# A change to a kernel

A Trainium2 kernel in raw Bass. Each change is traced through the code before it is run; then its result is given, and at the end why.

## The inputs

From the reference program:

~~~python
kernel_name = 'mk_gnn_ffn_d4_gnn_r8_7d5bf0'
~~~

The reference program's inputs, by name, type and shape:

~~~text
x: float32 [384, 1024]
src: int32 [12672]
dst: int32 [12672]
edge_type_5: int32 [12672]
edge_weight: float32 [12672]
L0_gnn_edge_type_weights: float32 [4]
L0_gnn_wq: float32 [1024, 1024]
L0_gnn_bq: float32 [1024]
L0_gnn_wk: float32 [1024, 1024]
L0_gnn_bk: float32 [1024]
L0_gnn_wv: float32 [1024, 1024]
L0_gnn_bv: float32 [1024]
L0_gnn_wiq: float32 [1024, 1024]
L0_gnn_biq: float32 [1024]
L0_gnn_wik: float32 [1024, 1024]
L0_gnn_bik: float32 [1024]
L0_gnn_wiv: float32 [1024, 1024]
L0_gnn_biv: float32 [1024]
L0_gnn_wo: float32 [1024, 1024]
L0_gnn_bo: float32 [1024]
L0_ffn_weight: float32 [1024, 1024]
L0_ffn_bias: float32 [1024]
L1_gnn_W1: float32 [1024, 512]
L1_gnn_b1: float32 [512]
L1_gnn_Wg: float32 [4, 1024, 1]
L1_gnn_bg: float32 [4, 1]
L1_ffn_gate_w: float32 [1024, 8]
L1_ffn_c_fc: float32 [8, 1024, 4096]
L1_ffn_fc_bias: float32 [8, 1, 4096]
L1_ffn_c_proj: float32 [8, 4096, 1024]
L1_ffn_proj_bias: float32 [8, 1, 1024]
L2_gnn_W: float32 [1024, 1024]
L2_gnn_b: float32 [1024]
L2_ffn_W_r: float32 [1024, 1024]
L2_ffn_W_k: float32 [1024, 1024]
L2_ffn_W_v: float32 [1024, 1024]
L2_ffn_mu_r: float32 [1024]
L2_ffn_mu_k: float32 [1024]
L3_gnn_W: float32 [1024, 1024]
L3_gnn_b: float32 [1024]
L3_ffn_Wr: float32 [1024, 8]
L3_ffn_br: float32 [8]
L3_ffn_W_up: float32 [4, 1024, 2730]
L3_ffn_b_up: float32 [4, 2730]
L3_ffn_W_down: float32 [8, 2730, 1024]
L3_ffn_b_down: float32 [8, 1024]
~~~

## The kernel

This version passes the check below. Parts that the changes do not touch are left out, as marked.

~~~python
import numpy as np
import concourse.bass as bass
from concourse import mybir
F32 = mybir.dt.float32
F32R = mybir.dt.float32r
BF16 = mybir.dt.bfloat16
F16 = mybir.dt.float16
I32 = mybir.dt.int32
ALU = mybir.AluOpType
ACT = mybir.ActivationFunctionType
AX = mybir.AxisListType
P = 128
N = 384
NT = N // P
D = 1024
KT = D // P
HALF = 512
E = 12672
ET = E // P
HEADS, HD = 16, 64
EXPERTS, CAP, HID = 8, 120, 4096
# ... lines 22 to 33 stand in the diff
SQ = 4
# ... lines 35 to 49 left out
    at, ends = 0, {}
# ... lines 51 to 57 left out
class Tally:
    def __init__(self, stages):
        self.start, at = {}, 0
# ... lines 61 to 64 left out
    def after(self, name, n=None):
        return self.start[name + ".end"] if n is None else self.start[name] + n
# ... lines 67 to 74 stand in the diff
        at = (sbuf_at[0] + 31) // 32 * 32
        sbuf_at[0] = at + nbytes
        return at
    def place(name, at, shape, dt):
        return nc.alloc_sbuf_tensor_at(name, shape, dt, offset=at)
    def new(name, shape, dt):
        size = 2 if dt in (BF16, F16) else 4
        return place(name, region(int(np.prod(shape[1:])) * size), shape, dt)
# ... lines 83 to 85 left out
    XR = region(12288)
    x = place("x_res", XR, [P, NT, D], F32)
    att_mask = place("att_mask", XR, [P, NT, N], F32)
    wq_t = [place(f"wq_t{i}", XR + 4608 + 2048 * i, [P, HALF], F32) for i in range(3)]
    counts = new("counts", [P, NT, N], F32)
    ident = new("ident", [P, P], F32)
    ones = new("ones", [P, P], F32)
    before = new("before", [P, P], F32)
# ... lines 94 to 96 left out
    node_iota = new("node_iota", [P, N], F16)
# ... lines 98 to 108 left out
    src_f = new("src_f", [P, ET], F32)
# ... lines 110 to 130 left out
    sml = {n: new("sml_" + n, [P, NT, EXPERTS], F32)
           for n in ("logit", "t1", "t2", "oh1", "oh2", "rank", "keep", "prob")}
# ... lines 133 to 139 stand in the diff
    WF = region(32768)
    assert sbuf_at[0] <= nc.sbuf_usable_end, (sbuf_at[0], nc.sbuf_usable_end)
    xn = place("xn", F0, [P, NT, D], F32)
    pair_hi = [place(f"pair_hi{i}", PA[i], [P, KT, N], F32R) for i in range(3)]
    pair_lo = [place(f"pair_lo{i}", PB[i], [P, KT, N], F32R) for i in range(3)]
# ... lines 145 to 150 left out
    key_f = place("key_f", PA[2] + 2048, [P, ET], F32)
# ... lines 152 to 154 left out
    key_diag = [place(f"key_diag{i}", PA[2] + 4096 + 1536 * i, [P, N], F32) for i in range(3)]
# ... lines 156 to 166 left out
    att_s = [place(f"att_s{i}", PB[0] + 4608 * i, [P, NT, N], F32) for i in range(2)]
    att_t = [place(f"att_t{i}", PB[2] + 4608 * i, [P, NT, N], F32) for i in range(2)]
# ... lines 169 to 177 stand in the diff
    gnn = place("gnn", PA[2], [P, NT, HALF], F32)
    g_c = place("g_c", PB[2], [P, NT, N], F32)
# ... lines 180 to 191 left out
    y_sb = place("y_sb", PA[2] + 8192, [P, D], F32)
# ... lines 193 to 196 left out
    give_t = place("give_t", PB[0] + 8192, [P, N], F32)
    ct = place("ct", WF + 24576, [P, NT, N], F32)
    h2 = place("h2", PA[1], [P, NT, D], F32)
    mix_a = [place(f"mix_a{i}", PA[2] + 1536 * i, [P, N], F32) for i in range(2)]
    mix_b = [place(f"mix_b{i}", PA[2] + 3072 + 1536 * i, [P, N], F32) for i in range(2)]
    mix_hi = [pair_hi[0], pair_hi[1]]
# ... lines 203 to 209 left out
    ohr_src = [place(f"ohr_src{i}", PA[2] + 1536 * i, [P, N], F32R) for i in range(3)]
    ohr_hi = [place(f"ohr_hi{i}", PA[2] + 4608 + 1536 * i, [P, N], F32R) for i in range(3)]
    ohr_lo = [place(f"ohr_lo{i}", PB[2] + 1536 * i, [P, N], F32R) for i in range(3)]
    ew_hi = new("ew_hi", [P, ET], F32R)
# ... lines 214 to 220 stand in the diff
    bank = [nc.alloc_psum_tensor(f"bank{i}", [P, HALF], F32) for i in range(8)]
    S = {}
    def sem(name):
        if name not in S:
            S[name] = nc.alloc_semaphore(name)
        return S[name]
# ... lines 227 to 230 left out
    in_small, x_in, wf_in = sem("in_small"), sem("x_in"), sem("wf_in")
    act_evac, dve_evac = sem("act_evac"), sem("dve_evac")
    var_ready, std_ready, xn_ready = sem("var_ready"), sem("std_ready"), sem("xn_ready")
    pe_bank = sem("pe_bank")
# ... lines 235 to 243 stand in the diff
        n = u // 2
        act.wait_ge(raw_full[n % RAW], 16 * (n // RAW + 1) + it * (16 * per // 2 // RAW))
        if u >= SPL:
            act.wait_ge(unit_used, u - SPL + 1 + it * per)
        act.activation(w_hi[u % SPL][:], raw[n % RAW][:, u % 2, :], ACT.Copy).then_inc(hi_done, 1)
    def split_lo(dve, u, it=0, per=0):
# ... lines 250 to 256 left out
    def mm2(pe, o, lh, ll, r, start, stop):
        pe.matmul(o, lh, r, start=start, stop=False)
# ... lines 259 to 264 stand in the diff
        t_end = [MOE_END[("U", j + 1)] for j in range(HCH - 1)] + [MOE_END[("D", HCH - 3)]]
        def sem(self, n):
            return sem("moe_" + n)
# ... lines 268 to 278 left out
        name, chunks, units, blocks, end = "ffn3", 6, FFN3_UNITS, FFN3_BLOCKS, FFN3_END
        w, sw, per, gb, func = P, P // 2, 2, (0, 3), ACT.Silu
        t_end = [FFN3_END[("U", j + 1)] for j in range(5)] + [FFN3_END[("D", 3)]]
        def sem(self, n):
            return sem("f3_" + n)
# ... lines 284 to 301 left out
    moe, ffn3 = Moe(), Ffn3()
    moe.xe_hi, moe.xe_lo = xe_hi, xe_lo
    ffn3.xe_hi, ffn3.xe_lo = x3_hi, x3_lo
    @block.sync
    def _(sp):
        def load(n, dst, src, it=0, per=0, inc=16):
            if n >= RAW:
                sp.wait_ge(lo_done, 2 * (n - RAW) + 2 + it * 2 * per)
            sp.dma_start(dst, src).then_inc(raw_full[n % RAW], inc)
        def square(name, w):
            v = w.rearrange("(a k p) (h n) -> h a p k n", p=P, k=4, n=HALF)
            for i in range(SQ):
# ... lines 314 to 319 stand in the diff
        sp.dma_start(wf[:], a["wf"].rearrange("(t p) c -> p t c", p=P)).then_inc(wf_in, 16)
# ... lines 321 to 323 left out
        for i in range(2):
# ... lines 325 to 330 stand in the diff
        fc_v = a["c_fc"].rearrange("e (a k p) (h n) -> e h a p k n", p=P, k=4, n=HALF)
# ... lines 332 to 345 left out
        sp.dma_start(proj_b[:], a["pb"]).then_inc(sem("pb_in"), 16)
        sp.dma_start(down_b[:], a["bd"]).then_inc(sem("bd_in"), 16)
# ... lines 348 to 395 left out
    def _(pool):
        pool.memset(ident[:], 0.0).then_inc(sem("pool_set"), 1)
        pool.memset(ones[:], 1.0).then_inc(sem("pool_set"), 1)
        pool.memset(ones_bf[:], 1.0).then_inc(sem("pool_set"), 1)
        pool.memset(row_sel[:], 0.0).then_inc(sem("pool_set"), 1)
        pool.memset(zeros_bf[:], 0.0).then_inc(consts, 1)
        pool.wait_ge(sem("pool_set"), 4)
        pool.affine_select(out=ident[:], in_=ident[:], compare_op=ALU.not_equal, fill=1.0, base=0,
                           pattern=[[-1, P]], channel_multiplier=1).then_inc(consts, 1)
        pool.affine_select(out=before[:], in_=ones[:], compare_op=ALU.is_gt, fill=0.0, base=0,
                           pattern=[[1, P]], channel_multiplier=-1).then_inc(consts, 1)
        pool.affine_select(out=before_bf[:], in_=ones_bf[:], compare_op=ALU.is_gt, fill=0.0, base=0,
                           pattern=[[1, P]], channel_multiplier=-1).then_inc(consts, 1)
        pool.affine_select(out=row_sel[:], in_=row_sel[:], compare_op=ALU.not_equal, fill=1.0, base=0,
                           pattern=[[1, EXPERTS], [0, P]], channel_multiplier=-1).then_inc(consts, 1)
        kw = dict(allow_small_or_imprecise_dtypes=True)
        pool.iota(node_iota[:], [[1, N]], base=0, channel_multiplier=0, **kw).then_inc(consts, 1)
        pool.iota(slot_iota[:], [[1, P]], base=0, channel_multiplier=0, **kw).then_inc(consts, 1)
# ... lines 414 to 424 stand in the diff
            act.dma_start(dst, src).then_inc(sem(s), 16)
# ... lines 426 to 443 left out
        at = [0]
# ... lines 445 to 461 left out
        def t_stage(name, dst, bias):
            b = unit_of(name)
            for h in range(2):
                hi_upto(b + 4 * h + 8)
                act.wait_ge(unit_used, b + 4 * h + 4)
                for o in range(4 * h, 4 * h + 4):
                    act.activation(dst[:, o, :], bank[o][:, 0:N], ACT.Identity,
                                   bias=bias[:, o:o + 1]).then_inc(act_evac, 1)
# ... lines 470 to 513 left out
        for kt in range(HALF // P):
# ... lines 515 to 539 left out
        def expert_act(L, e, last=False):
# ... lines 541 to 565 left out
        at[0] = unit_of("w2") + SPL
        layer_std(4)
        transposed_in("t4", pair_hi[0])
# ... lines 569 to 575 stand in the diff
                           scale=one_minus[("mu_r", "mu_k")[m]][:, kt:kt + 1]).then_inc(sem("mix_a"), 1)
# ... lines 577 to 591 stand in the diff
            act.wait_ge(unit_used, b + 4 * h + 4)
# ... lines 593 to 618 left out
        act.activation(sml["t2"][:], sml["t1"][:], ACT.Exp).then_inc(sem("sm_exp"), 1)
# ... lines 620 to 624 left out
    def _(dve):
        links = [0]
        def link(ins):
            links[0] += 1
            ins.then_inc(sem("dve_link"), 1)
            dve.wait_ge(sem("dve_link"), links[0])
        at = [0]
        def lo_upto(u):
# ... lines 633 to 646 stand in the diff
                    ins = dve.bn_stats(stats[:, nt, 6 * h:6 * h + 6], x[:, nt, h * HALF:(h + 1) * HALF])
# ... lines 648 to 662 left out
        def t_stage(name, hi, lo, bias):
            b = unit_of(name)
            for h in range(2):
                lo_upto(b + 4 * h + 8)
                for o in range(4 * h, 4 * h + 4):
# ... lines 668 to 707 stand in the diff
        dve.wait_ge(sem("tw_neg"), 1)
# ... lines 709 to 711 left out
        dve.wait_ge(x_in, 16)
# ... lines 713 to 721 left out
# ... lines 722 to 735 stand in the diff
                    t = bass.ds(9 * it + (3 * b + c), 1)
# ... lines 737 to 739 left out
        dve.wait_ge(sem("key_cmp"), ET // 3 + 3)
# ... lines 741 to 781 left out
# ... lines 782 to 788 stand in the diff
        lo_upto(unit_of("wiv"))
        def n_stage(name, done, stage_at=None):
            b = unit_of(name)
            for h in range(2):
                lo_upto(b + 4 * h + 8)
                dve.wait_ge(unit_used, b + 4 * h + 4)
                for nt in range(NT):
                    done(nt, h, bank[4 * h + nt]).then_inc(dve_evac, 1)
        def add_bias(dst, row):
# ... lines 798 to 805 stand in the diff
# ... lines 806 to 817 left out
        for h in range(HEADS):
# ... lines 819 to 826 left out
# ... lines 827 to 832 stand in the diff
                cols = slice(h * HALF, (h + 1) * HALF)
# ... lines 834 to 837 left out
        dve.wait_ge(x_in, 32)
        n_stage("wo", add_x_bias(brow[1]))
# ... lines 840 to 847 stand in the diff
                dve.wait_ge(pe_bank, PE_BANK.after(name, kt + 1))
# ... lines 849 to 884 left out
        for nt in range(NT):
            dve.tensor_tensor(gnn[:, nt, :], bank[nt][:], brow[1][:, 0:HALF], ALU.add).then_inc(dve_evac, 1)
        dve.wait_ge(dve_evac, DVE_EVAC.after("w1"))
        for nt in range(NT):
# ... lines 889 to 920 left out
        for nt in range(NT):
# ... lines 922 to 932 left out
        def spread(c):
            return col[c][:].unsqueeze(2).broadcast_to([P, NT, EXPERTS])
# ... lines 935 to 937 left out
            link(dve.tensor_tensor(sml["t1"][:], src[:], spread(m), ALU.is_equal))
            link(dve.tensor_tensor(sml["t1"][:], sml["t1"][:], pick, ALU.mult))
            link(dve.tensor_reduce(col["nmax"][:], sml["t1"][:], AX.X, ALU.max))
            link(dve.tensor_tensor(oh[:], sml["t1"][:], spread("nmax"), ALU.is_equal))
# ... lines 942 to 944 left out
        link(dve.scalar_tensor_tensor(sml["t2"][:], sml["oh1"][:], -BIG, sml["logit"][:], ALU.mult, ALU.add))
# ... lines 946 to 956 left out
        ranks = bank[1][:, 0:NT * 16].rearrange("p (t e) -> p t e", t=NT)
# ... lines 958 to 960 left out
        link(dve.scalar_tensor_tensor(sml["t1"][:], ranks[:, :, 0:EXPERTS], 1.0, sml["keep"][:], ALU.add, ALU.mult))
        link(dve.tensor_tensor(sml["prob"][:], sml["keep"][:], spread("p1"), ALU.mult))
        link(dve.tensor_tensor(sml["rank"][:], ranks[:, :, EXPERTS:16],
                               tot_sb[:].unsqueeze(1).broadcast_to([P, NT, EXPERTS]), ALU.add))
        link(dve.scalar_tensor_tensor(sml["keep"][:], sml["rank"][:], float(CAP), sml["oh2"][:], ALU.is_lt, ALU.mult))
        link(dve.scalar_tensor_tensor(sml["t2"][:], sml["rank"][:], 1.0, sml["keep"][:], ALU.add, ALU.mult))
        by_expert = lambda t: t[:, 0:EXPERTS, :].rearrange("p e t -> p t e")
        dve.scalar_tensor_tensor(by_expert(rank_e), sml["t1"][:], -1.0, sml["t2"][:], ALU.add, ALU.add)
        link(dve.tensor_tensor(sml["keep"][:], sml["keep"][:], spread("p2"), ALU.mult))
# ... lines 970 to 976 stand in the diff
            if not first:
# ... lines 978 to 983 left out
        def make_give(L, e):
            for nt in range(NT):
                for k in range(L.per):
                    i = bass.ds(L.per * e + k, 1)
# ... lines 988 to 1002 stand in the diff
                dve.tensor_tensor(L.xe_lo[:, 4 * g:4 * g + 4, :],
# ... lines 1004 to 1012 stand in the diff
                cols = slice(h * HALF, (h + 1) * HALF)
# ... lines 1014 to 1016 left out
        def expert_dve(L, e, last=False):
            ub = unit_of(L.name)
            for v in range(L.units):
# ... lines 1020 to 1042 left out
                if v == L.units - 1:
                    dve.wait_ge(unit_used, (ub + v + 1) + L.units * e)
                    for k in range(L.per):
                        rows = slice(k * 64, k * 64 + 64) if L.per == 2 else slice(0, L.w)
                        for h in range(2):
                            dve.tensor_copy(y_sb[rows, h * HALF:(h + 1) * HALF], bank[4 + 2 * k + h][rows, :]) \
# ... lines 1049 to 1055 stand in the diff
        add_results(moe, EXPERTS)
        at[0] = unit_of("w2") + SPL
        dve.wait_ge(moe.sem("comb_dve"), 6 * EXPERTS + 6)
# ... lines 1059 to 1062 left out
        for h in range(2):
            for nt in range(NT):
                cols = slice(h * HALF, (h + 1) * HALF)
                dve.wait_ge(pe_bank, PE_BANK.after("agg2", NT * h + nt + 1))
                dve.scalar_tensor_tensor(x[:, nt, cols], bank[3 * h + nt][:], dis["out2"][:, nt:nt + 1],
                                         x[:, nt, cols], ALU.mult, ALU.add).then_inc(dve_evac, 1)
        dve.wait_ge(dve_evac, DVE_EVAC.after("agg2"))
        for n in ("mu_r", "mu_k"):
            dve.tensor_scalar(one_minus[n][:], bias_cols[n][:], -1.0, 1.0, ALU.mult, ALU.add)
# ... lines 1072 to 1080 stand in the diff
                dve.scalar_tensor_tensor(mix_b[i % 2][:], bank[kt][:, 0:N],
                                         bias_cols[("mu_r", "mu_k")[m]][:, kt:kt + 1], mix_a[i % 2][:],
                                         ALU.mult, ALU.add).then_inc(sem("mix_b"), 1)
                dve.wait_ge(sem("mix_hi"), i + 1)
                dve.tensor_tensor(pair_lo[m][:, kt, :], mix_b[i % 2][:], pair_hi[m][:, kt, :].bitcast(F32),
                                  ALU.subtract).then_inc(sem("mix_lo"), 1)
# ... lines 1087 to 1101 left out
        dve.wait_ge(dve_evac, DVE_EVAC.after("wvv"))
# ... lines 1103 to 1105 left out
        with dve.Fori(0, ET // 3) as it:
# ... lines 1107 to 1113 stand in the diff
                                  ALU.is_equal, ALU.mult).then_inc(sem("ohr_ready"), 1)
        dve.wait_ge(pe_bank, PE_BANK.after("wt"))
# ... lines 1116 to 1153 left out
        dve.tensor_tensor(sml["t1"][:], sml["logit"][:], spread("m1"), ALU.subtract).then_inc(sem("sm_in"), 1)
        dve.wait_ge(sem("sm_exp"), 1)
        link(dve.tensor_reduce(col["sum"][:], sml["t2"][:], AX.X, ALU.add))
        link(dve.reciprocal(col["rec"][:], col["sum"][:]))
# ... lines 1158 to 1191 stand in the diff
        expert_dve(ffn3, GROUPS - 1, last=True)
        add_results(ffn3, GROUPS)
    @block.tensor
# ... lines 1195 to 1212 stand in the diff
                            w = slice(kk * HALF + o * P, kk * HALF + (o + 1) * P)
                            kt = 2 * j + kk
# ... lines 1215 to 1227 stand in the diff
                        w = slice(kk * HALF, (kk + 1) * HALF)
                        for nt in range(NT):
                            n = slice(nt * P, (nt + 1) * P)
                            ins = mm3(pe, bank[4 * h + nt][:], xh[:, kt, n], xl[:, kt, n],
# ... lines 1232 to 1239 stand in the diff
                pe.wait_ge(sem("key_diag"), 3 * it + (b + 1))
                pe.wait_ge(sem("key_cmp"), 3 * it + (b + 1))
                pe.matmul(bank[b][:, 0:N], ones[:], key_diag[b][:], start=True, stop=True).then_inc(pe_bank, 1)
        pe.wait_ge(sem("key_cmp"), ET // 3 + 3)
# ... lines 1244 to 1306 left out
        for h in range(HEADS):
# ... lines 1308 to 1315 left out
            if h:
# ... lines 1317 to 1326 stand in the diff
            for j in range(i, KT):
# ... lines 1328 to 1331 left out
                if i != j:
# ... lines 1333 to 1341 stand in the diff
            for nt in range(NT):
                for kt in range(KT):
# ... lines 1344 to 1352 stand in the diff
                ins = pe.transpose(bank[4 + m][:, st * P:(st + 1) * P], counts[:, st, m * P:(m + 1) * P], ident[:])
            ins.then_inc(pe_bank, 1)
        pe.wait_ge(dve_evac, DVE_EVAC.after("t2"))
# ... lines 1356 to 1358 left out
        for kt in range(HALF // P):
# ... lines 1360 to 1364 left out
        for nt in range(NT):
# ... lines 1366 to 1391 left out
        def logits(name, w):
# ... lines 1393 to 1396 left out
            ins.then_inc(pe_bank, 1)
        def small_T(src, b):
            for nt in range(NT):
# ... lines 1400 to 1413 stand in the diff
        pe.wait_ge(sem("oh_ready2"), 2)
        for nt in range(NT):
# ... lines 1416 to 1420 left out
                            start=(t == 0), stop=(t == NT - 1))
# ... lines 1422 to 1430 stand in the diff
                for k in range(4):
# ... lines 1432 to 1442 left out
        def combine(L, e, ks=range(6)):
# ... lines 1444 to 1450 left out
        def expert_pe(L, e, last=False):
# ... lines 1452 to 1493 left out
            for kind, j in L.blocks:
# ... lines 1495 to 1508 left out
                else:
                    down(j)
# ... lines 1511 to 1526 stand in the diff
                for dt in range(NT):
# ... lines 1528 to 1538 stand in the diff
        pe.wait_ge(dve_evac, DVE_EVAC.after("wvv"))
        for m in range(NT):
            ins = zero(m, True)
        ins.then_inc(sem("ohr_used"), 3)
# ... lines 1543 to 1548 stand in the diff
                    ins = pe.matmul(bank[m][:, 0:N], s, ohr_lo[b][:], start=False, stop=False, skip_group_check=True)
                ins.then_inc(sem("ohr_used"), 1)
# ... lines 1551 to 1556 left out
        ins.then_inc(pe_bank, 1)
        pe.wait_ge(sem("wt_norm"), 3)
        for kt in range(KT):
            for st in range(NT):
# ... lines 1561 to 1586 stand in the diff
        expert_pe(ffn3, GROUPS - 1, last=True)
# ... lines 1588 to 1592 left out
    cols = lambda v: c(_np.asarray(v).reshape(-1, P).T)
# ... lines 1594 to 1634 left out
~~~

## The check

Each version is built for the chip and then run in the instruction-level simulator with its race detector on. The run must end, and the outputs must be finite and agree with the reference within bounds. A version can fail by a data race, a semaphore race, a deadlock, NaN or inf, wrong values, a read of memory that it has not written, or a refusal by the build. The simulator fills memory that was never written with NaN and refuses most reads of bytes that still belong to an earlier tile.

## Change 1, to the kernel above

~~~diff
--- before.py
+++ after.py
@@ -22,12 +22,14 @@
 SMALL_LOADS = 18
 HCH = HID // HALF
 GROUPS, SLOTS, F3 = 4, 48, 2730
+LIFT, TRIFLE = 2.0 ** 64, 2.0 ** -100
 CH3 = [456] * 5 + [450]
 OFF3 = [sum(CH3[:j]) for j in range(6)]
 ROUNDS = 4
 EPS = 1e-5
 BIG = 1e30
 FP6_MAX, FP6_EPS = 7.5, 1e-30
+QCHUNKS = 2 * KT
 MAGIC = 1.5 * 2 ** 20
 EXP0 = 28
 GROUP_A = 51
@@ -67,8 +69,8 @@
 ACT_EVAC = Tally([("t0", 8), ("wq", 8), ("wk", 8), ("wiq", 8), ("wv", 8), ("wik", 8), ("to", 8), ("t1", 4),
                   ("t2", 8), ("t3", 4), ("t4", 8), ("wr", 6), ("wkk", 8), ("agg3", 8), ("t7", 4)])
 DVE_EVAC = Tally([("t0", 8), ("wq", 8), ("wk", 8), ("wv", 8), ("wiv", 6), ("to", 8), ("wo", 6), ("t1", 4),
-                  ("ffn", 6), ("t2", 8), ("w1", 3), ("t3", 4), ("pb", 6), ("t4", 8), ("w2", 6), ("agg2", 6),
-                  ("wkk", 8), ("wvv", 6), ("agg3", 8), ("w3", 6), ("t7", 4), ("bd", 6)])
+                  ("ffn", 6), ("t2", 8), ("w1", 3), ("t3", 4), ("t4", 8), ("w2", 6), ("agg2", 6),
+                  ("wkk", 8), ("wvv", 6), ("agg3", 8), ("w3", 6), ("t7", 4)])
 def program(nc, a, out):
     sbuf_at = [nc.sbuf_base]
     def region(nbytes):
@@ -133,7 +135,6 @@
     rank_e = new("rank_e", [P, EXPERTS + 2, NT], F32)
     prob_e = new("prob_e", [P, EXPERTS + 2, NT], F32)
     oh_bf = new("oh_bf", [P, NT, 2 * EXPERTS], BF16)
-    prob_t = new("prob_t", [EXPERTS, N], F32)
     F0 = region(12288)
     PA = [region(12288) for _ in range(3)]
     PB = [region(12288) for _ in range(3)]
@@ -169,9 +170,11 @@
     att_o = place("att_o", PA[1], [P, NT, D], F32)
     wf = place("wf", WF, [P, KT, D], F32)
     xdT = place("xdT", PA[1], [P, KT, N], F32)
+    wf_scale = new("wf_scale", [P, QCHUNKS * 16], F32)
     q_scale = new("q_scale", [P, D // 32], F32)
     q_rec = new("q_rec", [P, D // 32], F32)
-    xq_t = [place(f"xq_t{i}", PB[2] + 4096 * i, [P, D], F32) for i in range(3)]
+    xq_t = [place(f"xq_t{i}", PB[2] + 4096 * i, [P, D], F32) for i in range(2)]
+    xq_pool = [place(f"xq_pool{i}", PB[0] + 4096 * i, [P, D], F32) for i in range(2)]
     gnn_t = place("gnn_t", WF, [P, HALF // P, N], F32)
     proj_b = place("proj_b", WF + 16384, [EXPERTS, D], F32)
     down_b = place("down_b", WF + 20480, [EXPERTS, D], F32)
@@ -214,7 +217,7 @@
     ew_lo = new("ew_lo", [P, ET], F32)
     cmp_t = place("cmp_t", PA[2], [P, 2 * NT, N], F32)
     cmp_r = new("cmp_r", [P, 2, EXPERTS, NT], F32)
-    before3 = place("before3", PB[2], [P, NT, N], F32)
+    earlier3 = place("earlier3", PB[2], [P, NT, N], F32)
     s_t = place("s_t", PB[2] + 4608, [EXPERTS, N], F32)
     tot_sb = new("tot_sb", [P, EXPERTS], F32)
     assert sbuf_at[0] <= nc.sbuf_usable_end, (sbuf_at[0], nc.sbuf_usable_end)
@@ -235,9 +238,9 @@
     out_done = sem("out_done")
     PE_BANK = Tally([("t0", 8), ("edge_keys", ET // 3), ("codes_a", 1), ("codes_b", 1), ("to", 8),
                      ("wfT", 36), ("t1", 8), ("ffn", 6), ("t2", 8), ("ctT", 3), ("t3", 8),
-                     ("logits", 1), ("ranks", 1), ("probT", 1), ("pb", 6), ("t4", 8), ("agg2", 6), ("t5", 8),
+                     ("logits", 1), ("ranks", 1), ("probT", 1), ("t4", 8), ("agg2", 6), ("t5", 8),
                      ("wt", 1), ("win", 1), ("agg3", 8), ("t7", 8), ("logits3", 1), ("sT", 1), ("cmp", 8),
-                     ("gT", 1), ("bd", 6)])
+                     ("gT", 1)])
     def unit_of(name, n=0):
         return 2 * PIECE[name] + n
     def split_hi(act, u, it=0, per=0):
@@ -259,6 +262,50 @@
         return pe.matmul(o, ll, r, start=False, stop=stop)
     block_cm = nc.Block()
     block = block_cm.__enter__()
+    QFRONT, QSTEPS = 5, 13
+    def quant_step(eng, link, i, src, scale, magic, near, fused=True):
+        w = src.shape[1]
+        nb = w // 32
+        magic, near = magic[:, 0:w], near[:, 0:w] if near is not None else None
+        blocks = src.rearrange("p (b c) -> p b c", c=32)
+        spread = lambda v: v.unsqueeze(2).broadcast_to([P, nb, 32])
+        if i == 0:
+            link(eng.tensor_reduce(scale, blocks, AX.X, ALU.max, apply_absolute_value=True))
+        elif i == 1:
+            link(eng.tensor_scalar(scale, scale, 1.0 / FP6_MAX, FP6_EPS, ALU.mult, ALU.max))
+        elif i == 2:
+            link(eng.reciprocal(q_rec[:, 0:nb], scale))
+        elif i == 3:
+            link(eng.tensor_tensor(blocks, blocks, spread(q_rec[:, 0:nb]), ALU.mult))
+        elif i == 4:
+            link(eng.tensor_scalar(magic.bitcast(I32), src.bitcast(I32), 0x7F800000, None, ALU.bitwise_and))
+        elif i == 5:
+            link(eng.tensor_scalar(magic, magic, 1.0, MAGIC, ALU.max, ALU.mult))
+        elif i == 6:
+            link(eng.tensor_tensor(near, src, magic, ALU.add))
+        elif i == 7:
+            link(eng.tensor_tensor(near, near, magic, ALU.subtract))
+        elif i == 8:
+            link(eng.tensor_tensor(src, near, src, ALU.subtract))
+        elif i == 9:
+            if fused:
+                link(eng.scalar_tensor_tensor(src, src, 16 * MAGIC, magic, ALU.mult, ALU.is_ge))
+            else:
+                link(eng.tensor_scalar(src, src, 16 * MAGIC, None, ALU.mult))
+                link(eng.tensor_tensor(src, src, magic, ALU.subtract))
+        elif i == 10:
+            if fused:
+                link(eng.scalar_tensor_tensor(src, src, -1.0 / (8 * MAGIC), magic, ALU.mult, ALU.mult))
+            else:
+                link(eng.tensor_scalar(src, src, 0.0, -1.0 / (8 * MAGIC), ALU.is_ge, ALU.mult))
+                link(eng.tensor_tensor(src, src, magic, ALU.mult))
+        elif i == 11:
+            link(eng.tensor_tensor(near, near, src, ALU.add))
+        else:
+            link(eng.tensor_tensor(blocks, near.rearrange("p (b c) -> p b c", c=32), spread(scale), ALU.mult))
+    def weight_chunk(c):
+        return (wf[:, c // 2, (c % 2) * HALF:(c % 2 + 1) * HALF], wf_scale[:, c * 16:(c + 1) * 16],
+                wq_t[c % 2], wq_t[2])
     class Moe:
         name, chunks, units, blocks, end = "moe", HCH, MOE_UNITS, MOE_BLOCKS, MOE_END
         w, sw, per, gb, func = CAP, CAP, 1, (6, 7), ACT.Gelu
@@ -314,6 +361,9 @@
                 n = PIECE[name] + i
                 load(n, raw[n % RAW][:].rearrange("p s (k n) -> p (s k) n", n=HALF), v[i // 2, i % 2])
         sp.dma_start(x[:], a["x"].rearrange("(t p) c -> p t c", p=P)).then_inc(x_in, 16)
+        sp.wait_ge(sem("edges_in"), 5 * 16)
+        sp.wait_ge(x_in, 16)
+        sp.wait_ge(in_small, 16 * SMALL_LOADS)
         for name in ("wq", "wk"):
             square(name, a[name])
         sp.wait_ge(sem("mask_done"), 1)
@@ -325,6 +375,7 @@
             n = PIECE["w1"] + i
             load(n, raw[n % RAW][:].rearrange("p s (k n) -> p (s k) n", n=HALF), w1_v[i])
         sp.wait_ge(sem("o_ready"), HEADS)
+        sp.wait_ge(sem("wq_done"), QCHUNKS)
         sp.dma_start(x[:], a["x"].rearrange("(t p) c -> p t c", p=P)).then_inc(x_in, 16)
         sp.wait_ge(dve_evac, DVE_EVAC.after("wiv"))
         sp.dma_start(brow[0][:], a["bf"].partition_broadcast(P)).then_inc(sem("bf_in"), 16)
@@ -414,11 +465,38 @@
         pool.iota(pick_iota[:], [[-1, EXPERTS]], base=EXPERTS, channel_multiplier=0, **kw).then_inc(consts, 1)
         pool.iota(exp_i[:, 0:GROUP_A], [[4, GROUP_A]], base=EXP0, channel_multiplier=0).then_inc(consts, 1)
         pool.iota(exp_i[:, GROUP_A:ET], [[4, ET - GROUP_A]], base=EXP0, channel_multiplier=0).then_inc(consts, 1)
+        pool.wait_ge(sem("keys_ready"), 1)
+        with pool.Fori(0, ET // 9) as it:
+            for b in range(3):
+                pool.wait_ge(pe_bank, PE_BANK.after("edge_keys", b + 1) - 3 + 3 * it)
+                for c in range(3):
+                    ins = pool.tensor_scalar(key_diag[b][:, c * P:(c + 1) * P], ident[:],
+                                             key_f[:, bass.ds(9 * it + (3 * b + c), 1)], None, ALU.mult)
+                ins.then_inc(sem("key_diag"), 1)
+        links = [0]
+        def link(ins):
+            links[0] += 1
+            ins.then_inc(sem("pool_link"), 1)
+            pool.wait_ge(sem("pool_link"), links[0])
+        for c in range(QCHUNKS):
+            pool.wait_ge(sem("wq_front"), c + 1)
+            for i in range(QFRONT, QSTEPS):
+                quant_step(pool, link, i, *weight_chunk(c), fused=False)
+            pool.engine_nop().then_inc(sem("wq_done"), 1)
+        pool.wait_ge(sem("xq_front"), 1)
+        for i in range(QFRONT, QSTEPS):
+            quant_step(pool, link, i, xn[:, 0, :], wf_scale[:, 0:D // 32], *xq_pool, fused=False)
+        pool.engine_nop().then_inc(sem("xd_ready"), 1)
+        with pool.Fori(0, ET // 3) as it:
+            for b in range(3):
+                pool.wait_ge(sem("ohr_used"), 3 * it + (b + 1))
+                pool.tensor_scalar(ohr_src[b][:], node_iota[:], src_f[:, bass.ds(3 * it + b, 1)], None,
+                                   ALU.is_equal).then_inc(sem("ohr_src_ready"), 1)
         pool.wait_ge(dve_evac, DVE_EVAC.after("w3"))
-        pool.memset(before3[:], 1.0).then_inc(sem("pool_set"), 1)
+        pool.memset(earlier3[:], -TRIFLE).then_inc(sem("pool_set"), 1)
         pool.wait_ge(sem("pool_set"), 5)
-        pool.affine_select(out=before3[:], in_=before3[:], compare_op=ALU.is_gt, fill=0.0, base=0,
-                           pattern=[[P, NT], [-1, N]], channel_multiplier=1).then_inc(sem("before3_ready"), 1)
+        pool.affine_select(out=earlier3[:], in_=earlier3[:], compare_op=ALU.is_gt, fill=0.0, base=0,
+                           pattern=[[P, NT], [-1, N]], channel_multiplier=1).then_inc(sem("earlier3_ready"), 1)
     @block.scalar
     def _(act):
         def small(dst, src, s="in_small"):
@@ -569,7 +647,7 @@
         hi_upto(unit_of("w2") + 12)
         layer_std(5)
         def mix_prev(m, kt):
-            i = KT * m + kt
+            i = 2 * kt + m
             if i >= 2:
                 act.wait_ge(sem("mix_b"), i - 1)
             act.activation(mix_a[i % 2][:, 1:N], bank[kt][:, 0:N - 1], ACT.Copy,
@@ -577,15 +655,13 @@
         act.wait_ge(sem("mix_zero"), 1)
         act.wait_ge(pe_bank, PE_BANK.after("t5", 1))
         mix_prev(0, 0)
-        for m in range(2):
-            for kt in range(KT):
-                i = KT * m + kt
-                if i + 1 < 2 * KT:
-                    if m == 0 and kt + 1 < KT:
-                        act.wait_ge(pe_bank, PE_BANK.after("t5", kt + 2))
-                    mix_prev((i + 1) // KT, (i + 1) % KT)
-                act.wait_ge(sem("mix_b"), i + 1)
-                act.activation(mix_hi[m][:, kt, :], mix_b[i % 2][:], ACT.Copy).then_inc(sem("mix_hi"), 1)
+        for i in range(2 * KT):
+            kt, m = i // 2, i % 2
+            if i + 1 < 2 * KT:
+                act.wait_ge(pe_bank, PE_BANK.after("t5", (i + 1) // 2 + 1))
+                mix_prev((i + 1) % 2, (i + 1) // 2)
+            act.wait_ge(sem("mix_b"), i + 1)
+            act.activation(mix_hi[m][:, kt, :], mix_b[i % 2][:], ACT.Copy).then_inc(sem("mix_hi"), 1)
         b = unit_of("wr")
         for h in range(2):
             hi_upto(b + 4 * h + 8)
@@ -633,14 +709,18 @@
             while at[0] < u:
                 split_lo(dve, at[0])
                 at[0] += 1
-                quantised_weight(6)
-        qat = [None]
+                quantised_weight(1 + at[0] % 2)
+        fronts = [None]
         def quantised_weight(steps):
-            for i in range(steps):
-                if qat[0] is not None and qat[0] < 2 * KT * QSTEPS:
-                    c = qat[0] // QSTEPS
-                    quant_step(qat[0], wf[:, c // 2, (c % 2) * HALF:(c % 2 + 1) * HALF], wq_t)
-                    qat[0] += 1
+            for _ in range(steps):
+                if fronts[0] is not None and fronts[0] < QCHUNKS * QFRONT:
+                    c, i = fronts[0] // QFRONT, fronts[0] % QFRONT
+                    if i == QFRONT - 1 and c >= 2:
+                        dve.wait_ge(sem("wq_done"), c - 1)
+                    quant_step(dve, link, i, *weight_chunk(c))
+                    if i == QFRONT - 1:
+                        dve.engine_nop().then_inc(sem("wq_front"), 1)
+                    fronts[0] += 1
         def layer_norm(k):
             for nt in range(NT):
                 for h in range(2):
@@ -668,40 +748,6 @@
                     dve.wait_ge(act_evac, ACT_EVAC.after(name, o + 1))
                     dve.scalar_tensor_tensor(lo[:, o, :], bank[o][:, 0:N], bias[:, o:o + 1],
                                              hi[:, o, :].bitcast(F32), ALU.add, ALU.subtract).then_inc(dve_evac, 1)
-        QSTEPS = 13
-        def quant_step(i, src, t):
-            w = src.shape[1]
-            nb = w // 32
-            blocks = src.rearrange("p (b c) -> p b c", c=32)
-            spread = lambda v: v[:, 0:nb].unsqueeze(2).broadcast_to([P, nb, 32])
-            magic, near = t[0][:, 0:w], t[1][:, 0:w]
-            i = i % QSTEPS
-            if i == 0:
-                link(dve.tensor_reduce(q_scale[:, 0:nb], blocks, AX.X, ALU.max, apply_absolute_value=True))
-            elif i == 1:
-                link(dve.tensor_scalar(q_scale[:, 0:nb], q_scale[:, 0:nb], 1.0 / FP6_MAX, FP6_EPS, ALU.mult, ALU.max))
-            elif i == 2:
-                link(dve.reciprocal(q_rec[:, 0:nb], q_scale[:, 0:nb]))
-            elif i == 3:
-                link(dve.tensor_tensor(blocks, blocks, spread(q_rec), ALU.mult))
-            elif i == 4:
-                link(dve.tensor_scalar(magic.bitcast(I32), src.bitcast(I32), 0x7F800000, None, ALU.bitwise_and))
-            elif i == 5:
-                link(dve.tensor_scalar(magic, magic, 1.0, MAGIC, ALU.max, ALU.mult))
-            elif i == 6:
-                link(dve.tensor_tensor(near, src, magic, ALU.add))
-            elif i == 7:
-                link(dve.tensor_tensor(near, near, magic, ALU.subtract))
-            elif i == 8:
-                link(dve.tensor_tensor(src, near, src, ALU.subtract))
-            elif i == 9:
-                link(dve.scalar_tensor_tensor(src, src, 16 * MAGIC, magic, ALU.mult, ALU.is_ge))
-            elif i == 10:
-                link(dve.scalar_tensor_tensor(src, src, -1.0 / (8 * MAGIC), magic, ALU.mult, ALU.mult))
-            elif i == 11:
-                link(dve.tensor_tensor(near, near, src, ALU.add))
-            else:
-                link(dve.tensor_tensor(blocks, near.rearrange("p (b c) -> p b c", c=32), spread(q_scale), ALU.mult))
         dve.wait_ge(sem("edges_in"), 5 * 16)
         dve.wait_ge(consts, 10)
         dve.tensor_scalar(type_t[:], type_w[:], -1.0, None, ALU.mult).then_inc(sem("tw_neg"), 1)
@@ -722,14 +768,10 @@
         dve.wait_ge(sem("tw_ln"), 1)
         link(dve.tensor_scalar(type_sp[:], type_w[:], 0.0, None, ALU.max))
         link(dve.tensor_tensor(type_sp[:], type_sp[:], type_t[:], ALU.add))
+        dve.engine_nop().then_inc(sem("keys_ready"), 1)
         dve.engine_nop().then_inc(sem("key_cmp"), 3)
         lo_upto(4)
         with dve.Fori(0, ET // 9) as it:
-            for b in range(3):
-                for c in range(3):
-                    ins = dve.tensor_scalar(key_diag[b][:, c * P:(c + 1) * P], ident[:],
-                                            key_f[:, bass.ds(9 * it + (3 * b + c), 1)], None, ALU.mult)
-                ins.then_inc(sem("key_diag"), 1)
             for b in range(3):
                 dve.wait_ge(pe_bank, PE_BANK.after("edge_keys", b + 1) + 3 * it)
                 for c in range(3):
@@ -782,7 +824,7 @@
         dve.wait_ge(in_small, 16 * SMALL_LOADS)
         t_stage("wq", pair_hi[1], pair_lo[1], bias_cols["bq"])
         dve.wait_ge(wf_in, 16)
-        qat[0] = 0
+        fronts[0] = 0
         t_stage("wk", pair_hi[2], pair_lo[2], bias_cols["bk"])
         lo_upto(unit_of("wv"))
         t_stage("wv", pair_hi[1], pair_lo[1], bias_cols["bv"])
@@ -798,8 +840,6 @@
             return lambda nt, h, ps: dve.tensor_tensor(dst[:, nt, h * HALF:(h + 1) * HALF], ps[:],
                                                        row[:, h * HALF:(h + 1) * HALF], ALU.add)
         n_stage("wiv", add_bias(v2, brow[0]))
-        quantised_weight(2 * KT * QSTEPS)
-        dve.engine_nop().then_inc(sem("wf_ready"), 1)
         def head_scores(h):
             dve.wait_ge(sem("sc_pe"), h + 1)
             if h >= 2:
@@ -827,6 +867,8 @@
             link(dve.reciprocal(erec[h % 2][:], esum[h % 2][:]))
             if h:
                 head_out(h - 1)
+            quantised_weight(2)
+        quantised_weight(QCHUNKS * QFRONT)
         head_out(HEADS - 1)
         def add_x_bias(row):
             def done(nt, h, ps):
@@ -840,8 +882,12 @@
         dve.wait_ge(dve_evac, DVE_EVAC.after("wo"))
         layer_norm(1)
         dve.wait_ge(xn_ready, 6)
-        for i in range(NT * QSTEPS):
-            quant_step(i, xn[:, i // QSTEPS, :], xq_t)
+        for i in range(QFRONT):
+            quant_step(dve, link, i, xn[:, 0, :], wf_scale[:, 0:D // 32], xq_pool[0], None)
+        dve.engine_nop().then_inc(sem("xq_front"), 1)
+        for nt in range(1, NT):
+            for i in range(QSTEPS):
+                quant_step(dve, link, i, xn[:, nt, :], q_scale[:], xq_t[0], xq_t[1])
         dve.engine_nop().then_inc(sem("xd_ready"), 1)
         def transposed_odd(name, dst):
             for kt in range(1, KT, 2):
@@ -970,7 +1016,6 @@
         dve.tensor_tensor(by_expert(prob_e), sml["prob"][:], sml["keep"][:], ALU.add).then_inc(sem("routed"), 1)
         dve.tensor_tensor(sml["oh1"][:], sml["prob"][:], sml["keep"][:], ALU.add).then_inc(sem("prob_ready"), 1)
         dve.wait_ge(pe_bank, PE_BANK.after("probT"))
-        dve.tensor_copy(prob_t[:], bank[2][0:EXPERTS, 0:N]).then_inc(sem("prob_t_ready"), 1)
         dve.wait_ge(sem("routed"), 1)
         dve.wait_ge(sem("prob_ready"), 1)
         def make_take(L, e, first=False):
@@ -988,15 +1033,7 @@
                     ins = dve.tensor_scalar(give[:, nt, k * L.sw:(k + 1) * L.sw], slot_iota[:, 0:L.sw],
                                             rank_e[:, i, nt], prob_e[:, i, nt], ALU.is_equal, ALU.mult)
             ins.then_inc(L.sem("give"), 1)
-        def add_to_x(name, banks, at0=0):
-            for h in range(2):
-                for nt in range(NT):
-                    cols = slice(h * HALF, (h + 1) * HALF)
-                    dve.wait_ge(pe_bank, PE_BANK.after(name, NT * h + nt + 1))
-                    dve.tensor_tensor(x[:, nt, cols], x[:, nt, cols], bank[banks + 3 * h + nt][:], ALU.add) \
-                        .then_inc(dve_evac, 1)
         make_take(moe, 0, first=True)
-        add_to_x("pb", 0)
         def gathered_low(L, e):
             for g in range(2):
                 dve.wait_ge(L.sem("xe_hi"), 2 * e + (g + 1))
@@ -1004,9 +1041,11 @@
                                   bank[L.gb[g]][:, 0:4 * L.w].rearrange("p (k c) -> p k c", k=4),
                                   L.xe_hi[:, 4 * g:4 * g + 4, :].bitcast(F32), ALU.subtract) \
                     .then_inc(L.sem("xe_lo"), 1)
-        def no_results(L):
+        def biases_first(L, rows):
             dve.memset(y_sb[:], 0.0)
-            dve.memset(give_t[:], 0.0).then_inc(L.sem("y"), 1)
+            link(dve.memset(give_t[:], 0.0))
+            dve.tensor_copy(y_sb[0:EXPERTS, :], rows[:])
+            dve.tensor_copy(give_t[0:EXPERTS, :], bank[2][0:EXPERTS, 0:N]).then_inc(L.sem("y"), 1)
         def add_results(L, e, ks=range(6)):
             for k in ks:
                 nt, h = k // 2, k % 2
@@ -1049,7 +1088,8 @@
                                 .then_inc(L.sem("y"), 1)
                 if not (last and v + SPL >= L.units):
                     L.split_lo(dve, v + SPL, e)
-        no_results(moe)
+        dve.wait_ge(sem("pb_in"), 16)
+        biases_first(moe, proj_b)
         gathered_low(moe, 0)
         with dve.Fori(0, EXPERTS) as e:
             expert_dve(moe, e)
@@ -1072,9 +1112,9 @@
         dve.memset(mix_a[0][:, 0:1], 0.0)
         dve.memset(mix_a[1][:, 0:1], 0.0).then_inc(sem("mix_zero"), 1)
         layer_norm(5)
-        for m in range(2):
-            for kt in range(KT):
-                i = KT * m + kt
+        for kt in range(KT):
+            for m in range(2):
+                i = 2 * kt + m
                 dve.wait_ge(sem("mix_a"), i + 1)
                 if i >= 2:
                     dve.wait_ge(sem("mix_lo"), i - 1)
@@ -1107,7 +1147,6 @@
             for b in range(3):
                 t = bass.ds(3 * it + b, 1)
                 dve.wait_ge(sem("ohr_used"), 3 * it + (b + 1))
-                dve.tensor_scalar(ohr_src[b][:], node_iota[:], src_f[:, t], None, ALU.is_equal)
                 dve.tensor_scalar(ohr_hi[b][:], node_iota[:], dst_f[:, t], ew_hi[:, t].bitcast(F32),
                                   ALU.is_equal, ALU.mult)
                 dve.tensor_scalar(ohr_lo[b][:], node_iota[:], dst_f[:, t], ew_lo[:, t],
@@ -1158,34 +1197,29 @@
         dve.tensor_tensor(sml["prob"][:], sml["t2"][:], spread("rec"), ALU.mult).then_inc(sem("sm_ready"), 1)
         dve.wait_ge(sem("sm_ready"), 1)
         dve.wait_ge(pe_bank, PE_BANK.after("sT"))
-        dve.tensor_copy(s_t[:], bank[1][0:EXPERTS, 0:N]).then_inc(sem("s_t_ready"), 1)
-        dve.wait_ge(sem("before3_ready"), 1)
-        three = lambda v: v.rearrange("p (t c) -> p t c", t=NT)
+        dve.tensor_scalar(sml["rank"][:], sml["prob"][:], LIFT, None, ALU.mult).then_inc(sem("s_t_ready"), 1)
+        dve.tensor_scalar(s_t[:], bank[1][0:EXPERTS, 0:N], LIFT, None, ALU.mult).then_inc(sem("s_t_ready"), 1)
+        dve.wait_ge(sem("earlier3_ready"), 1)
+        dve.wait_ge(sem("s_t_ready"), 2)
         for e in range(EXPERTS):
             dve.wait_ge(pe_bank, PE_BANK.after("cmp", e + 1))
             for nt in range(NT):
-                own = sml["prob"][:, nt, e:e + 1]
-                dve.scalar_tensor_tensor(three(cmp_t[:, nt, :]), three(bank[e][:, 0:N]), own,
-                                         ones[:].unsqueeze(1).broadcast_to([P, NT, P]),
-                                         ALU.is_gt, ALU.mult, accum_out=cmp_r[:, 0, e, nt:nt + 1])
-                ins = dve.scalar_tensor_tensor(cmp_t[:, NT + nt, :], bank[e][:, 0:N], own, before3[:, nt, :],
-                                               ALU.is_equal, ALU.mult, accum_out=cmp_r[:, 1, e, nt:nt + 1])
+                ins = dve.scalar_tensor_tensor(cmp_t[:, (NT * e + nt) % (2 * NT), :], bank[e][:, 0:N],
+                                               sml["rank"][:, nt, e:e + 1], earlier3[:, nt, :],
+                                               ALU.subtract, ALU.is_gt, accum_out=cmp_r[:, 0, e, nt:nt + 1])
             link(ins)
-        link(dve.tensor_tensor(cmp_r[:, 0, :, :], cmp_r[:, 0, :, :], cmp_r[:, 1, :, :], ALU.add))
         link(dve.tensor_scalar(cmp_r[:, 1, :, :], cmp_r[:, 0, :, :], float(SLOTS), 1000.0, ALU.is_ge, ALU.mult))
         dve.tensor_tensor(rank_e[:, 0:EXPERTS, :], cmp_r[:, 0, :, :], cmp_r[:, 1, :, :], ALU.add)
         link(dve.scalar_tensor_tensor(sml["keep"][:], cmp_r[:, 0, :, :].rearrange("p e t -> p t e"), float(SLOTS),
                                       sml["prob"][:], ALU.is_lt, ALU.mult))
         dve.tensor_copy(by_expert(prob_e), sml["keep"][:]).then_inc(sem("chosen"), 1)
         dve.wait_ge(pe_bank, PE_BANK.after("gT"))
-        dve.tensor_copy(prob_t[:], bank[2][0:EXPERTS, 0:N]).then_inc(sem("prob_t_ready"), 1)
         dve.wait_ge(sem("chosen"), 1)
         for i in range(2):
             dve.memset(act_sb[i][:], 0.0)
         make_take(ffn3, 0, first=True)
-        add_to_x("bd", 0)
-        dve.wait_ge(dve_evac, DVE_EVAC.after("bd"))
-        no_results(ffn3)
+        dve.wait_ge(sem("bd_in"), 16)
+        biases_first(ffn3, down_b)
         gathered_low(ffn3, 0)
         with dve.Fori(0, GROUPS - 1) as g:
             expert_dve(ffn3, g)
@@ -1195,18 +1229,28 @@
     def _(pe):
         def unit_wait(u, it=0, per=0):
             pe.wait_ge(lo_done, u + 1 + it * per)
-        def transposes(name, src, free=None):
-            for kt in range(KT):
-                for nt in range(NT):
+        def transposes(src, layer=None):
+            for nt in range(NT):
+                if layer is not None:
+                    pe.wait_ge(xn_ready, NT * layer + nt + 1)
+                for kt in range(KT):
                     ins = pe.transpose(bank[kt][:, nt * P:(nt + 1) * P], src[:, nt, kt * P:(kt + 1) * P], ident[:])
-                ins.then_inc(pe_bank, 1)
-        def t_stage(name, xh, xl, free):
+                    if nt == NT - 1:
+                        ins.then_inc(pe_bank, 1)
+        def parts_ready(name, j, first):
+            if name == "mix":
+                pe.wait_ge(sem("mix_lo"), 2 * max(2 * j + 2, first))
+            else:
+                pe.wait_ge(dve_evac, DVE_EVAC.after(name, max(2 * j + 2, first)))
+        def t_stage(name, xh, xl, free, ready=None):
             b = unit_of(name)
             for h in range(2):
                 if free:
                     free(h)
                 for j in range(4):
                     u = b + 4 * h + j
+                    if ready and h == 0:
+                        parts_ready(ready, j, 4)
                     unit_wait(u)
                     for o in range(4):
                         for kk in range(2):
@@ -1215,13 +1259,15 @@
                             ins = mm3(pe, bank[4 * h + o][:, 0:N], w_hi[u % SPL][:, w], w_lo[u % SPL][:, w],
                                       xh[:, kt, :], xl[:, kt, :], start=(kt == 0), stop=(kt == KT - 1))
                     ins.then_inc(unit_used, 1)
-        def n_stage(name, xh, xl, free, halves=2):
+        def n_stage(name, xh, xl, free, halves=2, ready=None):
             b = unit_of(name)
             for h in range(halves):
                 if free:
                     free(h)
                 for j in range(4):
                     u = b + 4 * h + j
+                    if ready and h == 0:
+                        parts_ready(ready, j, NT)
                     unit_wait(u)
                     for kk in range(2):
                         kt = 2 * j + kk
@@ -1232,8 +1278,7 @@
                                       w_hi[u % SPL][:, w], w_lo[u % SPL][:, w], start=(kt == 0), stop=(kt == KT - 1))
                     ins.then_inc(unit_used, 1)
         pe.wait_ge(consts, 10)
-        pe.wait_ge(xn_ready, 3)
-        transposes("t0", xn)
+        transposes(xn, 0)
         pe.wait_ge(dve_evac, DVE_EVAC.after("t0"))
         with pe.Fori(0, ET // 9) as it:
             for b in range(3):
@@ -1317,10 +1362,9 @@
                 values(h - 1)
         values(HEADS - 1)
         pe.wait_ge(sem("o_ready"), HEADS)
-        transposes("to", att_o)
-        pe.wait_ge(dve_evac, DVE_EVAC.after("to"))
-        n_stage("wo", pair_hi[0], pair_lo[0], None)
-        pe.wait_ge(sem("wf_ready"), 1)
+        transposes(att_o)
+        n_stage("wo", pair_hi[0], pair_lo[0], None, ready="to")
+        pe.wait_ge(sem("wq_done"), QCHUNKS)
         pe.wait_ge(dve_evac, DVE_EVAC.after("wo"))
         n = 0
         for i in range(KT):
@@ -1333,9 +1377,9 @@
                     ins = pe.transpose(b[:, P:2 * P], wf[:, j, i * P:(i + 1) * P], ident[:])
                 ins.then_inc(pe_bank, 1)
                 n += 1
-        pe.wait_ge(sem("xd_ready"), 1)
+        pe.wait_ge(sem("xd_ready"), 2)
         pe.wait_ge(sem("wfT_out"), 36)
-        transposes("t1", xn)
+        transposes(xn)
         pe.wait_ge(act_evac, ACT_EVAC.after("t1"))
         pe.wait_ge(dve_evac, DVE_EVAC.after("t1"))
         for h in range(2):
@@ -1344,9 +1388,8 @@
                     ins = pe.matmul(bank[4 * h + nt][:], xdT[:, kt, nt * P:(nt + 1) * P],
                                     wf[:, kt, h * HALF:(h + 1) * HALF], start=(kt == 0), stop=(kt == KT - 1))
                 ins.then_inc(pe_bank, 1)
-        pe.wait_ge(xn_ready, 9)
         pe.wait_ge(dve_evac, DVE_EVAC.after("ffn"))
-        transposes("t2", xn)
+        transposes(xn, 2)
         for m in range(NT):
             pe.wait_ge(dve_evac, DVE_EVAC.after("t2", 4 + m + 1))
             for st in range(NT):
@@ -1400,14 +1443,8 @@
                 ins = pe.matmul(bank[b][0:EXPERTS, nt * P:(nt + 1) * P], src[:, nt, :], ident[:],
                                 start=True, stop=True)
             ins.then_inc(pe_bank, 1)
-        def bias_sum(rows):
-            for h in range(2):
-                for nt in range(NT):
-                    pe.matmul(bank[3 * h + nt][:], prob_t[:, nt * P:(nt + 1) * P], rows[:, h * HALF:(h + 1) * HALF],
-                              start=True, stop=True).then_inc(pe_bank, 1)
-        pe.wait_ge(xn_ready, 12)
         pe.wait_ge(sem("x3"), 1)
-        transposes("t3", xn)
+        transposes(xn, 3)
         pe.wait_ge(act_evac, ACT_EVAC.after("t3"))
         pe.wait_ge(dve_evac, DVE_EVAC.after("t3"))
         logits("logits", gate1)
@@ -1422,9 +1459,6 @@
         ins.then_inc(pe_bank, 1)
         pe.wait_ge(sem("prob_ready"), 1)
         small_T(sml["oh1"], 2)
-        pe.wait_ge(sem("prob_t_ready"), 1)
-        pe.wait_ge(sem("pb_in"), 16)
-        bias_sum(proj_b)
         def gather(L, e):
             pe.wait_ge(L.sem("take"), e + 1)
             for g in range(2):
@@ -1511,16 +1545,13 @@
                     if j == C - 3:
                         turn(C - 1)
         pe.wait_ge(sem("nat_lo_done"), 1)
-        pe.wait_ge(dve_evac, DVE_EVAC.after("pb"))
         gather(moe, 0)
         with pe.Fori(0, EXPERTS) as e:
             expert_pe(moe, e)
         combine(moe, EXPERTS)
-        pe.wait_ge(xn_ready, 15)
         pe.wait_ge(moe.sem("comb_dve"), 6 * EXPERTS + 6)
-        transposes("t4", xn)
-        pe.wait_ge(dve_evac, DVE_EVAC.after("t4"))
-        n_stage("w2", pair_hi[0], pair_lo[0], None)
+        transposes(xn, 4)
+        n_stage("w2", pair_hi[0], pair_lo[0], None, ready="t4")
         pe.wait_ge(dve_evac, DVE_EVAC.after("w2"))
         for h in range(2):
             for nt in range(NT):
@@ -1528,11 +1559,9 @@
                     ins = pe.matmul(bank[3 * h + nt][:], ct[:, dt, nt * P:(nt + 1) * P],
                                     h2[:, dt, h * HALF:(h + 1) * HALF], start=(dt == 0), stop=(dt == NT - 1))
                 ins.then_inc(pe_bank, 1)
-        pe.wait_ge(xn_ready, 18)
         pe.wait_ge(dve_evac, DVE_EVAC.after("agg2"))
-        transposes("t5", xn)
-        pe.wait_ge(sem("mix_lo"), 2 * KT)
-        n_stage("wr", pair_hi[0], pair_lo[0], None)
+        transposes(xn, 5)
+        n_stage("wr", pair_hi[0], pair_lo[0], None, ready="mix")
         t_stage("wkk", pair_hi[1], pair_lo[1], lambda h: pe.wait_ge(act_evac, ACT_EVAC.after("wr", 3 * h + 3)))
         pe.wait_ge(dve_evac, DVE_EVAC.after("wkk"))
         n_stage("wvv", pair_hi[2], pair_lo[2], None)
@@ -1543,6 +1572,7 @@
         with pe.Fori(0, ET // 3) as it:
             for b in range(3):
                 pe.wait_ge(sem("ohr_ready"), 3 * it + (b + 1))
+                pe.wait_ge(sem("ohr_src_ready"), 3 * it + (b + 1))
                 for m in range(NT):
                     s = ohr_src[b][:, m * P:(m + 1) * P]
                     pe.matmul(bank[m][:, 0:N], s, ohr_hi[b][:], start=False, stop=False, skip_group_check=True)
@@ -1561,26 +1591,20 @@
                 ins = pe.matmul(bank[kt][:, 0:N], xn[:, st, kt * P:(kt + 1) * P], wtmat[:, st, :],
                                 start=(st == 0), stop=(st == NT - 1))
             ins.then_inc(pe_bank, 1)
-        pe.wait_ge(dve_evac, DVE_EVAC.after("agg3"))
-        n_stage("w3", pair_hi[0], pair_lo[0], None)
-        pe.wait_ge(xn_ready, 24)
+        n_stage("w3", pair_hi[0], pair_lo[0], None, ready="agg3")
         pe.wait_ge(dve_evac, DVE_EVAC.after("w3"))
-        transposes("t7", xn)
+        transposes(xn, 7)
         pe.wait_ge(act_evac, ACT_EVAC.after("t7"))
         pe.wait_ge(dve_evac, DVE_EVAC.after("t7"))
         logits("logits3", gate3)
         pe.wait_ge(sem("sm_ready"), 1)
         small_T(sml["prob"], 1)
-        pe.wait_ge(sem("s_t_ready"), 1)
+        pe.wait_ge(sem("s_t_ready"), 2)
         for e in range(EXPERTS):
             pe.matmul(bank[e][:, 0:N], row_sel[:, e, :], s_t[:], start=True, stop=True).then_inc(pe_bank, 1)
         pe.wait_ge(sem("chosen"), 1)
         small_T(sml["keep"], 2)
-        pe.wait_ge(sem("prob_t_ready"), 2)
-        pe.wait_ge(sem("bd_in"), 16)
-        bias_sum(down_b)
         pe.wait_ge(sem("nat_lo_done"), 2)
-        pe.wait_ge(dve_evac, DVE_EVAC.after("bd"))
         gather(ffn3, 0)
         with pe.Fori(0, GROUPS - 1) as g:
             expert_pe(ffn3, g)
~~~

### Trace

1. Hunks in order.
- Constants `LIFT`, `TRIFLE`, `QCHUNKS` = 16; tallies lose "pb" and "bd"; `prob_t` removed.
- New `wf_scale` [128,256]; `xq_t` cut to two; `xq_pool` at PB[0]; `before3` renamed `earlier3`.
- `quant_step` shared between engines; `weight_chunk` uses `wq_t[c % 2]` and `wq_t[2]`.
- SP: three start waits, plus `wq_done` before the second `x` load.
- Pool: takes the `key_diag` loop, quant steps 5..12, `ohr_src`, and the `earlier3` fill.
- ACT, DVE: mix order i = 2·kt+m. DVE: quant fronts, `keys_ready`, `xq_front`, `biases_first`, fused rank compare.
- PE: transposes run nt-outer, `parts_ready` added, `bias_sum` removed, waits changed.

2. SP start waits. Can they block? `small` issues `in_small` loads from ACT, and `x_in` comes from SP's own earlier DMA. The issuer of `edges_in` is left out. No printed cycle.

3. Weight quantisation. DVE runs steps 0..4 of chunk c, each linked, then increments `wq_front`. Pool waits `wq_front` ≥ c+1 and runs steps 5..12.
- Magic buffer `wq_t[c % 2]`: DVE writes it at step 4 after `wq_done` ≥ c−1. For c=2 that is 1 (chunk 0 finished); for c=15 it is 14 (chunk 13 finished). Same parity in both, so reuse is ordered.
- `wq_t[2]` is pool-only, `q_rec` DVE-only, and each chunk has its own 16 `wf_scale` columns.
- `wq_t` ends at XR+4608+6144 = 10752 and is overwritten by the `x` reload, which now waits `wq_done` ≥ 16. The last pool link precedes that increment.
- DVE drains all 80 fronts before `head_out(HEADS - 1)`; pool progress needs only the fronts. No cycle.
- Pool operands are all SBUF, and the `fused=False` forms give the same values: src·16·MAGIC − magic ≥ 0 matches the fused `is_ge`, up to rounding. Whether pool accepts these ALU ops, the Trainium skill does not say.

4. `xq` split. DVE writes `wf_scale[:, 0:32]` and `xq_pool[0]` after the "wo" stage, which follows the `x` reload and so all of `wq_done`. `near` None is handled, since `near[:, 0:w] if near is not None else None` binds to the second tuple element. Pool then works on `xn[:, 0, :]` while DVE works on nt 1 and 2. `xd_ready` gets two increments and PE waits for 2. PB[0] also holds `pair_lo[0]`, last read by PE in "wo", which `dve.wait_ge(dve_evac, DVE_EVAC.after("wo"))` covers.

5. The `key_diag` loop on pool. PE_BANK has "t0" at 0..8, so `after("edge_keys", n)` = 8+n. Pool waits `pe_bank` ≥ 8+(b+1)−3+3·it.
- it=0: thresholds 6, 7, 8, met by the t0 transposes.
- it=1, b=0: 9, which is PE's matmul that read `key_diag[0]`. Write-after-read is ordered.
- Last trip, it=10, b=2: 38, the trip-9 matmul on b=2.
- `key_f` is covered by `keys_ready`, placed after linked DVE work; the lines writing `key_f` are left out.
- PE waits `key_diag` ≥ 3·it+b+1, with 33 increments in all. Counts agree.

6. `ohr_src` on pool. It waits `ohr_used` ≥ 3·it+b+1. The first three counts come from PE after `DVE_EVAC.after("wvv")`, so `pair_hi[2]` in PA[2] is free. PE now also waits `ohr_src_ready`. DVE waits on the same threshold for the other buffers.

7. Transposes nt-outer. `pe_bank` still gets 8 increments, at nt=2, in kt order. The layer waits reach 3·layer+3, which gives 3, 9, 12, 15, 18 and 24 as before. The waits that free the banks still precede each call.

8. `parts_ready` in `n_stage`, h=0. It writes banks 0..2 after 3 evacuations (j=0: max(2,3)). It reads kt = 2j, 2j+1 after 2j+2 evacuations. At j=3 it waits for 8, so banks 4..6 are free for h=1. For "to", "t4" and "agg3" the tally has 8 DVE entries. That these run in kt order, each after ACT's hi copy, rests on lines left out; the printed `t_stage` has that form. For "mix", j=0 waits `mix_lo` ≥ 6, covering kt 0..2 for both m, and j=3 waits 16. ACT's bank read precedes `mix_a`, which precedes `mix_b` and `mix_lo`. Bank 2 is released before PE writes it.

9. Mix order. Buffer parity is now m. ACT writes `mix_a[m]` after `mix_b` ≥ i−1, which is step i−2. With i = 2kt+1, could ACT read `bank[kt]` for step i while DVE reads `bank[kt]` for step i−1? ACT issues `mix_prev` for i+1 before `act.wait_ge(sem("mix_b"), i + 1)`. Take loop i=0: `mix_prev(1, 0)` has inner i=1, so it has no wait, and it reads `bank[0]`. DVE's step 0 waits only `mix_a` ≥ 1, then reads `bank[0][:, 0:N]`. The two reads overlap on the same bank. In the old order ACT was on bank kt+1 at that moment. The Trainium skill, "PSUM — Partial Sum Buffer", states that ScalarE and VectorE reading one bank and quadrant together collide, read against read included. The same overlap recurs at every kt: inner i=3 waits `mix_b` ≥ 2, while DVE step 2 reads `bank[1]` unordered. This is an unordered same-bank pair.

10. `biases_first`. DVE reads `bank[2]` after waiting for "probT". PE previously waited on `prob_t_ready` before rewriting it. The next printed PE work is `gather(moe, 0)` into banks 6 and 7. The first combine needs `y`, which is incremented on that read; the MoE bodies are left out.
- For ffn3, `gb` = (0, 3), and `gather` waits `take`. `small_T(sml["keep"], 2)` follows `chosen`.
- Removed with "bd": `pe.wait_ge(dve_evac, DVE_EVAC.after("bd"))`. Banks 0 and 3 were last read in the compare loop, before `chosen`.
- The `y_sb` memset has no increment of its own; the link sits on the following memset, in DVE queue order. `give_t` at PB[0]+8192 is written before it is read.

11. Rank compare. `s_t` and `sml["rank"]` are both scaled by 2^64, which is exact. The test (other − own) > `earlier3` counts ties only where the threshold is −TRIFLE, meaning earlier nodes. This matches the old sum. DVE reads `sml["prob"]` after `sm_ready`, and `s_t_ready` ≥ 2 covers both writes. `cmp_t` slots repeat after two values of e, with a link in between. `pool_set` reaches 5 as before.

12. Weighing. The counts balance and no deadlock appears. The one unordered pair found is in step 9: ACT's `mix_prev(1, kt)` and DVE's read of `bank[kt]`, with nothing ordering them on any trip. Both are reads, so a detector tracking only writes would let it pass. The check, however, counts PSUM bank conflicts as races. Builder refusal of a pool op is possible but not shown by any line. The forecast is a PSUM bank conflict in the mix stage.

Verdict before the run: it fails with a data race (chance of passing: 42 in 100).

### Result

The version failed with a data race.

~~~text
PsumBankConflict: PSUM bank conflict (core 0): DVE READ(bank0) and the earlier Activation READ(bank0) both use PSUM bank 0, partitions 0-31, and nothing orders them: the earlier instruction is Activation instruction #1210 and engine DVE is only synchronized with Activation instructions through #1209.
Prior Instruction I-2953 : ACT Activation wait:S[pe_bank]>=138 out=[dt.float32@mix_a1_224_set+1:[[384, 128], [1, 383]]] in=[dt.float32@bank0_set:[[512, 128], [1, 383]], 0, dt.float32@om_mu_k_85_set:[[8, 128], [1, 1]], 0] func=ActivationFunctionType.Copy  update:S[mix_a]++1
Current Instruction I-5924 : DVE TensorScalarPtr wait:S[mix_a]>=1 out=[dt.float32@mix_b0_225_set:[[384, 128], [1, 384]]] in=[dt.float32@bank0_set:[[512, 128], [1, 384]], dt.float32@bc_mu_r_82_set:[[8, 128], [1, 1]], dt.float32@mix_a0_223_set:[[384, 128], [1, 384]]] op0=AluOpType.mult reverse0=False op1=AluOpType.add reverse1=False apply_transpose=False is_tensor_scalar_addr=False is_scalar_tensor_tensor=True is_tensor_tensor_scan=False negate_second_output=False  update:S[mix_b]++1
~~~

## Trying a fix

Step 9 found it: Activation #1210, waiting `pe_bank` ≥ 138, is `mix_prev(1, 0)` reading bank0 into `mix_a1`; DVE I-5924 is step 0, waiting only `mix_a` ≥ 1. DVE must await both ACT reads, `mix_a` ≥ 2·kt+2, before its first read of `bank[kt]`, for every kt.

~~~diff
--- before.py
+++ after.py
@@ -1116,5 +1116,5 @@
             for m in range(2):
                 i = 2 * kt + m
-                dve.wait_ge(sem("mix_a"), i + 1)
+                dve.wait_ge(sem("mix_a"), 2 * kt + 2)
                 if i >= 2:
                     dve.wait_ge(sem("mix_lo"), i - 1)
~~~

Both ACT reads of `bank[kt]` now precede both DVE reads, and ACT's next read is of the next bank. No cycle appears: `mix_prev(1, kt)` needs `mix_b` ≥ 2·kt, which the preceding DVE steps supply, and ACT issues it before waiting for step 2·kt. Counts, buffers and space stay as they were. The remaining risk is a later fault: the "agg3" overlap, `ohr_src` on Pool, the rank compare or the ffn3 start. Chance of passing: 84 in 100.

The patched version passed the check.

The run confirms that DVE's wait for `mix_a` ≥ 2·kt+2 removes the conflict and that no later fault in the forecast's list shows in the simulator; the patched version was not run on a chip. The patch cures the fault and keeps the new order. It gives up one overlap: ACT's second read of `bank[kt]` beside DVE's first step on it. No other printed place needs mending.

## Why change 1 failed

The rule is in the message and in the Trainium skill, "PSUM — Partial Sum Buffer": two engines on one bank and quadrant at the same time collide, read against read included; the page gives status 1004 and mostly wrong data for the colliding reads. A chip would be harmed whenever the reads overlap (not run).

Before the change the same waits sufficed: the order `KT * m + kt` gave consecutive steps different banks, and ACT ran only one step ahead.

The trace in hindsight. Step 9 decided it, with the right pair and the right cause.

The result settles the doubt in step 12: the detector counts an unordered read against read on one PSUM bank. It also settles that the build accepts the pool ops, left open in steps 3 and 12, since the program reached the simulator. The patched version touches neither the pool quantisation, nor `biases_first`, nor `parts_ready`, and it passed.

Steps 2, 5, 8 and 10 rested in part on left-out lines. The trace named no second fault, and the run of the patched version showed none.

To carry over. When a loop in which ScalarE runs one step ahead of VectorE is reordered, list the PSUM bank of each consecutive pair of steps. If the two engines' accesses in neighbouring steps share a bank and quadrant and no wait orders one after the other, that is a conflict even when both only read.
